# A change to a kernel

A Trainium2 kernel in raw Bass. Each change is traced through the code before it is run; then its result is given, and at the end why.

## The inputs

From the reference program:

~~~python
kernel_name = 'mk_gnn_preln_d1_gnn_r8_a548f8'
~~~

The reference program's inputs, by name, type and shape:

~~~text
x: float32 [6250, 256]
src: int32 [206250]
dst: int32 [206250]
edge_attr_32: float32 [206250, 32]
L0_gnn_W_n2m: float32 [128, 256]
L0_gnn_W_r2m: float32 [128, 32]
L0_gnn_Wl: float32 [128, 128]
L0_gnn_bl: float32 [128]
L0_gnn_Wr: float32 [128, 128]
L0_gnn_br: float32 [128]
L0_gnn_We: float32 [128, 128]
L0_gnn_att: float32 [8, 16]
L0_gnn_bias: float32 [128]
L0_gnn_W_m2n: float32 [256, 128]
~~~

## The kernel

This version passes the check below. Parts that the changes do not touch are left out, as marked.

~~~python
from contextlib import ExitStack
import numpy as np
import concourse.bass as bass
from concourse import mybir
FP32, BF16, I32 = mybir.dt.float32, mybir.dt.bfloat16, mybir.dt.int32
ALU, ACT, AX = mybir.AluOpType, mybir.ActivationFunctionType, mybir.AxisListType
P = 128
N, D_NODE, D_MSG, D_RBF, HEADS = 6250, 256, 128, 32, 8
D_HEAD = D_MSG // HEADS
E = 206250
TILES = 4
GROUP = TILES * P
SPLIT = 2
PIECE = GROUP // SPLIT
PT = TILES // SPLIT
PIECES = -(-E // PIECE)
OVERLAP = PIECES * PIECE - E
WINDOWS = -(-N // P)
LAST_ROWS = N - (WINDOWS - 1) * P
STEPS = -(-(PIECES + WINDOWS - 1) // SPLIT)
PARTS = 3
HC = D_HEAD + 2
MSG = HEADS * HC
CNT = MSG + 1
AGG = CNT + D_RBF
BIG = 2.0 ** 100
FAR = -2.0 ** 99
NO_NODE = 1 << 20
NO_ROW = WINDOWS * P
EPS = 1e-5
SLOPE = 0.2
RING = 24
SRING = 8
MRING = 3
UNROLL = 48
BATCH = 8
BATCHES = -(-STEPS // BATCH)
MASK_ROWS = BATCHES * BATCH
WALK = SPLIT * MASK_ROWS
META_ROWS = WALK - (WINDOWS - 1)
CHUNKS = -(-MASK_ROWS // P)
LAG = BATCH + 9
ROWS = BATCH * HEADS
SEQ = 2 * SPLIT * BATCH + 1
MASK = PIECE + 1
FIRST = MASK
LAST = FIRST + PIECE
MASKS = LAST + PIECE + 3
XCHUNKS = 6
WRING = 4
FB = 7
FBATCH = WINDOWS // FB
assert FB * FBATCH == WINDOWS
def sweep(eng, start, lo, hi, end, ring, unroll):
    rounds = (hi - lo) // unroll
    for k in range(start, lo):
        yield k, k % ring, k // ring
    with eng.Fori(0, rounds) as b:
        for i in range(lo, lo + unroll):
            yield b * unroll + i, i % ring, b * (unroll // ring) + i // ring
    for k in range(lo + rounds * unroll, end):
        yield k, k % ring, k // ring
def inside(j, count):
    return not isinstance(j, int) or 0 <= j < count
def one(k):
    return slice(k, k + 1) if isinstance(k, int) else bass.DynSlice(k, 1)
def entries(nc, engine, tab, k, top):
    at_k = slice(SPLIT * k, SPLIT * k + SPLIT) if isinstance(k, int) else bass.DynSlice(SPLIT * k, SPLIT)
    _, values = nc.values_load_multi_w_load_instructions(
        tab[0:1, at_k], engines=[engine], min_val=0, max_val=top,
        skip_runtime_bounds_check_because="the prologue counts the walk's windows and edges within these bounds")
    return values
def parts_of(parts, w, i):
    return parts[:, one(w), i].rearrange("p a d -> p (a d)")
def settled(eng, value):
    return value if isinstance(value, int) else eng.snap(eng.to_reg(value))
def high(words):
    return words.bitcast(BF16).rearrange("p (c two) -> p c two", two=2)[:, :, 1]
def at(tile, w):
    if isinstance(w, int):
        return tile[:, w]
    return tile[:, bass.DynSlice(w, 1), :].rearrange("p a d -> p (a d)")
def gat_kernel(nc, x, src, dst, edge_attr, W_n2m, W_r2m, Wl, bl, Wr, br, We, att, bias, W_m2n, out):
    xl_table = nc.dram_tensor("xl_table", (WINDOWS * P + 1, D_MSG), FP32, kind="Internal").ap()
    meta_dram = nc.dram_tensor("meta_dram", (META_ROWS, 3, PIECE), I32, kind="Internal").ap()
    slot_dram = nc.dram_tensor("slot_dram", (MASK_ROWS, GROUP), BF16, kind="Internal").ap()
    masks_dram = nc.dram_tensor("masks_dram", (WALK, MASKS), BF16, kind="Internal").ap()
    with ExitStack() as ctx:
        def sb(name, shape, dt=FP32):
            return ctx.enter_context(nc.sbuf_tensor(name, shape, dt))
# ... lines 91 to 106 left out
        banks = ctx.enter_context(nc.psum_tensor("banks", [P, 8, 512], FP32))
# ... lines 108 to 116 left out
def prologue(nc, banks, xl_table, meta_dram, slot_dram, masks_dram, inputs,
             xr_parts, ident, ident16, ones, iota_n, node_of, att_bc, att_pad, Wc, Wc2, W_outT,
             bias_col, minus_slot, src_tab, win_tab, edge_tab):
    x, src, dst, W_n2m, W_r2m, Wl, bl, Wr, br, We, att, bias, W_m2n = inputs
    full_w = WINDOWS - 1
    xc = full_w // XCHUNKS
    full_p = PIECES - 1
    real = PIECE - OVERLAP
    with ExitStack() as ctx:
        def sb(name, shape, dt=FP32):
            return ctx.enter_context(nc.sbuf_tensor(name, shape, dt))
        def sem(name):
            return ctx.enter_context(nc.semaphore(name))
        x_sb = sb("x_sb", [P, WINDOWS, D_NODE])
# ... lines 131 to 133 left out
        rows = sb("rows", [P, CHUNKS, SPLIT, 3, PIECE], I32)
        pads = rows[0:META_ROWS - PIECES, 0, 0]
        keys = sb("keys", [P, CHUNKS, GROUP + 2])
        slots16 = sb("slots16", [P, CHUNKS, GROUP], BF16)
        minus_rows = sb("minus_rows", [P, 2, GROUP])
        src_rows = sb("src_rows", [P, 2, GROUP])
        masks_b = sb("masks_b", [P, CHUNKS, SPLIT, MASKS], BF16)
# ... lines 141 to 151 left out
        plus_base = sb("plus_base", [P, CHUNKS * SPLIT])
        minus_base = sb("minus_base", [P, CHUNKS * SPLIT])
# ... lines 154 to 179 left out
        x_in = [sem(f"x_in{i}") for i in range(XCHUNKS + 1)]
# ... lines 181 to 184 left out
        rows_in = [sem(f"rows_in{i}") for i in range(CHUNKS)]
        ones_ready, ident_zero, ident_ready, iotas_int, iotas_ready, pads_ready, x_tail_zero, far_ready = map(
            sem, ("ones_ready", "ident_zero", "ident_ready", "iotas_int", "iotas_ready", "pads_ready",
                  "x_tail_zero", "far_ready"))
        root_ready, ident16_ready, wT_done, wT_ready, w_prod, w_copied = map(
            sem, ("root_ready", "ident16_ready", "wT_done", "wT_ready", "w_prod", "w_copied"))
        ends_set, runs_ready, starts_ready, firsts_ready, masks_ready = map(
            sem, ("ends_set", "runs_ready", "starts_ready", "firsts_ready", "masks_ready"))
        halo_set, head_set, pad_set, att_placed, w2_set, w2_ready = map(
            sem, ("halo_set", "head_set", "pad_set", "att_placed", "w2_set", "w2_ready"))
        lasts_ready, lasts_spread, counted, clipped, first_ready, begun_ready, walk_spread, walk_done, \
            tabs_ready = map(sem, ("lasts_ready", "lasts_spread", "counted", "clipped", "first_ready",
                                   "begun_ready", "walk_spread", "walk_done", "tabs_ready"))
        col_set, col_ready, base_ready, piece_ready, keys_ready, conv_ready, slots_ready, tab_done, tab_copied = map(
# ... lines 199 to 201 left out
            sem, ("bn_done", "mv_done", "var_done", "std_done", "rstd_done", "shift_done"))
        h_ready, hT_done, hT_ready, proj_done, lr_ready, hi_ready, rest_ready, mid_ready, lo_ready = map(
            sem, ("h_ready", "hT_done", "hT_ready", "proj_done", "lr_ready", "hi_ready", "rest_ready", "mid_ready",
                  "lo_ready"))
        ctx.callback(nc.all_engine_barrier, sems_to_clear=range(x_in[0].num, lo_ready.num + 1))
        block = ctx.enter_context(nc.Block())
        hT_ps, proj_ps = [banks[:, i] for i in (0, 1)], [banks[:, i] for i in (2, 3)]
        wps, cps = [banks[:, i] for i in (4, 5)], [banks[:, i] for i in (6, 7)]
        col_ps = banks[:, 7, WALK // 2:WALK // 2 + CHUNKS * SPLIT]
        tab_ps = [banks[:, i].rearrange("p (t r) -> p t r", t=TILES) for i in range(4)]
        n_weights = 5 + TILES + 5
        n_meta = 10
        masks_made = [5 + 5 * i for i in range(CHUNKS * SPLIT)]
        masks_sent = [14 + 10 * c for c in range(CHUNKS)]
        chunk_rows = [min(P, MASK_ROWS - c * P) for c in range(CHUNKS)]
# ... lines 217 to 219 left out
        def _(sp):
# ... lines 221 to 225 left out
            sp.dma_start(meta_dram[full_p, 1, 0:OVERLAP].rearrange("(k a) -> k a", a=1),
                         bass.AP(dst.tensor, E - real, [[0, OVERLAP], [1, 1]])).then_inc(meta_out, 16)
            sp.wait_ge(pads_ready, 2)
            sp.dma_start(meta_dram[PIECES:META_ROWS], pads).then_inc(meta_out, 16)
            for i in (0, 2):
                sp.dma_start(meta_dram[full_p:PIECES, i, 0:OVERLAP], pads[0:1, i, 0:OVERLAP]).then_inc(meta_out, 16)
            xw = x[0:full_w * P, :].rearrange("(w p) d -> p w d", p=P)
            for c in range(XCHUNKS):
                sp.dma_start(x_sb[:, c * xc:(c + 1) * xc, :], xw[:, c * xc:(c + 1) * xc, :]).then_inc(x_in[c], 16)
            sp.wait_ge(x_tail_zero, 1)
            sp.dma_start(x_sb[0:LAST_ROWS, full_w, :], x[full_w * P:N, :]).then_inc(x_in[XCHUNKS], 16)
            sp.wait_ge(halo_set, 2)
            sp.wait_ge(keys_ready, CHUNKS * SPLIT)
            r, c = chunk_rows[-1], CHUNKS - 1
            for to, of, there, here in ((0, GROUP, 0, 1), (GROUP + 1, 1, 1, 0)):
                for n, chunks in ((P, slice(0, c)), (r, slice(c, CHUNKS))):
                    sp.dma_start(keys[here:n - there, chunks, to:to + 1], keys[there:n - here, chunks, of:of + 1],
                                 allow_slow_non_contiguous=True).then_inc(halo_in, 16)
            sp.dma_start(keys[0:1, 1:CHUNKS, 0:1], keys[P - 1:P, 0:c, GROUP:GROUP + 1],
                         allow_slow_non_contiguous=True).then_inc(halo_in, 16)
            sp.dma_start(keys[P - 1:P, 0:c, GROUP + 1:], keys[0:1, 1:CHUNKS, 1:2],
                         allow_slow_non_contiguous=True).then_inc(halo_in, 16)
            for c, r in enumerate(chunk_rows):
                sp.wait_ge(slots_ready, c + 1)
                sp.dma_start(slot_dram[c * P:c * P + r], slots16[0:r, c]).then_inc(slots_out, 16)
            sp.wait_ge(far_ready, 3)
            sp.dma_start(xl_table[NO_ROW:NO_ROW + 1, :], far_row[:]).then_inc(far_out, 16)
            for w in range(WINDOWS):
                sp.wait_ge(lr_ready, w + 1)
                sp.dma_start(xl_table[w * P:(w + 1) * P, :], lr_sb[:, w % WRING, 0:D_MSG]).then_inc(lr_out[w % WRING], 16)
                if w in masks_sent:
                    c = masks_sent.index(w)
                    r = chunk_rows[c]
                    sp.wait_ge(masks_ready, (c + 1) * SPLIT)
                    sp.dma_start(masks_dram[c * P * SPLIT:(c * P + r) * SPLIT].rearrange("(k q) m -> k q m", q=SPLIT),
                                 masks_b[0:r, c]).then_inc(masks_out, 16)
            sp.wait_ge(masks_out, 16 * CHUNKS)
            sp.wait_ge(far_out, 16)
            sp.wait_ge(slots_out, 16 * CHUNKS)
            sp.wait_ge(meta_out, 16 * n_meta)
            for s in range(WRING):
                sp.wait_ge(lr_out[s], 16 * (-(-(WINDOWS - s) // WRING)))
        @block.gpsimd
        def _(pool):
            nc.gpsimd.memset(ones[:], 1.0).then_inc(ones_ready, 1)
            nc.gpsimd.memset(ident[:], 0.0).then_inc(ident_zero, 1)
            nc.gpsimd.memset(x_sb[:, full_w, :], 0.0).then_inc(x_tail_zero, 1)
            nc.gpsimd.memset(pads[:, 0], NO_ROW).then_inc(pads_ready, 1)
            nc.gpsimd.memset(pads[:, 1:3], NO_NODE).then_inc(pads_ready, 1)
            nc.gpsimd.memset(keys[:, :, 0:1], -float(NO_NODE)).then_inc(halo_set, 1)
            nc.gpsimd.memset(keys[:, :, GROUP + 1:GROUP + 2], -float(NO_NODE)).then_inc(halo_set, 1)
            nc.gpsimd.iota(iota_ni[:], pattern=[[1, P]], base=0, channel_multiplier=0).then_inc(iotas_int, 1)
            nc.gpsimd.iota(iota_si, pattern=[[1, WALK]], base=0, channel_multiplier=0).then_inc(iotas_int, 1)
            nc.gpsimd.iota(iota_wi[:], pattern=[[0, 1]], base=0, channel_multiplier=1).then_inc(iotas_int, 1)
            nc.gpsimd.iota(entry_ci[:], pattern=[[SPLIT * P, CHUNKS], [1, SPLIT]], base=0, channel_multiplier=SPLIT
                           ).then_inc(iotas_int, 1)
            nc.gpsimd.memset(of_head[:], 1.0).then_inc(head_set, 1)
            nc.gpsimd.memset(att_pad[:], 0.0).then_inc(pad_set, 1)
            pool.wait_ge(head_set, 1)
            nc.gpsimd.affine_select(out=of_head[:], in_=of_head[:], compare_op=ALU.is_ge, fill=0.0, base=0,
                                    pattern=[[-D_HEAD, HEADS]], channel_multiplier=1).then_inc(head_set, 1)
            pool.wait_ge(head_set, 2)
            nc.gpsimd.affine_select(out=of_head[:], in_=of_head[:], compare_op=ALU.is_ge, fill=0.0, base=D_HEAD - 1,
                                    pattern=[[D_HEAD, HEADS]], channel_multiplier=-1).then_inc(head_set, 1)
            pool.wait_ge(ident_zero, 1)
            nc.gpsimd.affine_select(out=ident[:], in_=ident[:], compare_op=ALU.not_equal, fill=1.0, base=0,
                                    pattern=[[-1, P]], channel_multiplier=1).then_inc(ident_ready, 1)
            pool.wait_ge(ident_ready, 1)
            nc.gpsimd.tensor_copy(ident16[:], ident[:]).then_inc(ident16_ready, 1)
            pool.wait_ge(piece_ready, 2)
            pool.wait_ge(meta_out, 16 * n_meta)
            for c, r in enumerate(chunk_rows):
                for q in range(SPLIT):
                    i = c * SPLIT + q
                    pool.indirect_dma_start(out=rows[0:r, c, q].rearrange("p i e -> p (i e)"), out_offset=None,
                                            in_=meta_dram.rearrange("g i e -> g (i e)"),
                                            in_offset=bass.IndirectOffsetOnAxis(ap=piece_col[0:r, i:i + 1], axis=0)
                                            ).then_inc(rows_in[c], 16)
            for w, s, r in sweep(pool, 0, WRING, WINDOWS - 2, WINDOWS + 2, WRING, WRING):
                if inside(w, WINDOWS):
                    pool.wait_ge(lr_ready, w + 1)
                    nc.gpsimd.tensor_copy(parts_of(xr_parts, w, 0), lr_sb[:, s, D_MSG:]).then_inc(hi_ready, 1)
                if inside(w - 1, WINDOWS):
                    pool.wait_ge(rest_ready, w)
                    nc.gpsimd.tensor_copy(parts_of(xr_parts, w - 1, 1), rest[:, (s - 1) % WRING]).then_inc(mid_ready, 1)
                if inside(w - 2, WINDOWS):
                    pool.wait_ge(mid_ready, w - 1)
                    nc.gpsimd.tensor_tensor(parts_of(xr_parts, w - 2, 2), rest[:, (s - 2) % WRING],
                                            parts_of(xr_parts, w - 2, 1), ALU.subtract).then_inc(lo_ready, 1)
        @block.scalar
        def _(act):
            act.dma_start(lasts_i[0:1, 0:full_p], dst[0:full_p * PIECE].rearrange("(g k) -> k g", k=PIECE)[
                PIECE - 1:PIECE, :], allow_slow_non_contiguous=True).then_inc(lasts_in, 16)
            act.dma_start(lasts_i[0:1, full_p:PIECES], dst[E - 1:E].rearrange("(a k) -> a k", a=1)
                          ).then_inc(lasts_in, 16)
            act.dma_start(W1[:], W_n2m).then_inc(weights_in, 16)
            for i, w in enumerate((Wl, Wr, We)):
                act.dma_start(Wlre[:, i], w).then_inc(weights_in, 16)
            for t in range(TILES):
                act.dma_start(Wr2m[:, t], W_r2m).then_inc(weights_in, 16)
            act.dma_start(Wout[:], W_m2n.rearrange("(c p) m -> p c m", p=P)).then_inc(weights_in, 16)
            act.dma_start(lr_row[0:1, 0:D_MSG], bl.rearrange("(a k) -> a k", a=1)).then_inc(weights_in, 16)
            act.dma_start(lr_row[0:1, D_MSG:], br.rearrange("(a k) -> a k", a=1)).then_inc(weights_in, 16)
            act.dma_start(att_row[0:1, :].rearrange("a (h d) -> a h d", h=HEADS),
                          att.rearrange("(a h) d -> a h d", a=1)).then_inc(weights_in, 16)
            act.dma_start(bias_col[:], bias.rearrange("(p a) -> p a", a=1)).then_inc(weights_in, 16)
            act.dma_start(att_col[:], att.rearrange("h (d a) -> (h d) a", a=1)).then_inc(weights_in, 16)
            act.wait_ge(ones_ready, 1)
            nc.scalar.activation(root[:], ones[:, 0:1], ACT.Sqrt).then_inc(root_ready, 1)
            act.wait_ge(wT_done, 5)
            nc.scalar.activation(WlreT[:].rearrange("p i d -> p (i d)"), wps[0][:, 0:3 * P], ACT.Copy).then_inc(wT_ready, 1)
            nc.scalar.activation(W_outT[:], wps[1][:, 0:2 * P], ACT.Copy).then_inc(wT_ready, 1)
            act.wait_ge(w_prod, 7)
            nc.scalar.activation(Wall[:].rearrange("p b d -> p (b d)"), wps[0], ACT.Copy).then_inc(w_copied, 1)
            nc.scalar.activation(Wc[:], wps[1][:, 0:D_MSG], ACT.Copy).then_inc(w_copied, 1)
            nc.scalar.activation(att_bc[:], wps[1][:, D_MSG:2 * D_MSG], ACT.Copy).then_inc(w_copied, 1)
            nc.scalar.activation(lr_bias[:], wps[1][:, 2 * D_MSG:4 * D_MSG], ACT.Copy).then_inc(w_copied, 1)
            for c, r in enumerate(chunk_rows):
                act.wait_ge(keys_ready, (c + 1) * SPLIT)
                nc.scalar.activation(slots16[0:r, c], keys[0:r, c, 1:GROUP + 1], ACT.Copy).then_inc(slots_ready, 1)
                act.wait_ge(tab_done, c + 1)
                for i, tab in enumerate((minus_slot, src_tab)):
                    to = tab[:, c * P * TILES:(c * P + r) * TILES].rearrange("p (r t) -> p t r", t=TILES)
                    nc.scalar.activation(to, tab_ps[c % 2 * 2 + i][:, :, 0:r], ACT.Copy).then_inc(tab_copied, 1)
            act.wait_ge(var_done, 1)
            nc.scalar.activation(std[:], var_eps[:], ACT.Sqrt).then_inc(std_done, 1)
            act.wait_ge(shift_done, 1)
            for w, s, _ in sweep(act, -2, WRING, WINDOWS - 2, WINDOWS, WRING, WRING):
                if inside(w + 2, WINDOWS):
                    if inside(w, WINDOWS):
                        act.wait_ge(hT_done, w + 1)
                    nc.scalar.activation(h[:, s % 2], at(x_sb, w + 2), ACT.Relu, bias=shift[:, one(w + 2)],
                                         scale=rstd[:, one(w + 2)]).then_inc(h_ready, 1)
                if inside(w + 1, WINDOWS):
                    act.wait_ge(hT_done, w + 2)
# ... lines 361 to 365 left out
        def _(pe):
# ... lines 367 to 394 left out
                             start=True, stop=True).then_inc(w_prod, 1)
            nc.tensor.matmul(wps[1][:, D_MSG:2 * D_MSG], ones[0:1, :], att_row[:], start=True, stop=True
                             ).then_inc(w_prod, 1)
            nc.tensor.matmul(wps[1][:, 2 * D_MSG:4 * D_MSG], ones[0:1, :], lr_row[:], start=True, stop=True
                             ).then_inc(w_prod, 1)
            for c, r in enumerate(chunk_rows):
                pe.wait_ge(conv_ready, (c + 1) * (SPLIT + 1))
                if c >= 2:
                    pe.wait_ge(tab_copied, 2 * (c - 1))
                for t in range(TILES):
                    i, q = divmod(t, SPLIT)
                    for n, of in enumerate((minus_rows, src_rows)):
                        mm = nc.tensor.transpose(tab_ps[c % 2 * 2 + n][:, t, 0:r],
                                                 of[0:r, c % 2, q * PIECE + i:(q + 1) * PIECE:PT], ident[0:r, 0:r])
                mm.then_inc(tab_done, 1)
            pe.wait_ge(w_copied, 4)
            w_of = Wall[:].rearrange("p b r -> p (b r)")
            pe.wait_ge(tab_copied, 2 * CHUNKS)
            for w, s, _ in sweep(pe, -1, WRING, WINDOWS - 2, WINDOWS, WRING, WRING):
                if inside(w + 1, WINDOWS):
# ... lines 415 to 429 left out
        def _(dve):
            def stats(c):
                for w in range(c * xc, (c + 1) * xc if c < XCHUNKS - 1 else WINDOWS):
                    if w % xc == 0:
                        dve.wait_ge(x_in[w // xc], 16)
                    if w == full_w:
                        dve.wait_ge(x_tail_zero, 1)
                    nc.vector.bn_stats(bn[:, w], x_sb[:, w]).then_inc(bn_done, 1)
                    if w:
                        dve.wait_ge(bn_done, w)
                        nc.vector.bn_aggr(mv[:, w - 1], bn[:, w - 1]).then_inc(mv_done, 1)
# ... lines 441 to 446 left out
            dve.wait_ge(iotas_ready, 4)
            nc.vector.tensor_scalar(bound_w[:], node_of[:], float(P), None, ALU.mult).then_inc(iotas_ready, 1)
            dve.wait_ge(lasts_in, 32)
            nc.vector.tensor_copy(lasts, lasts_i).then_inc(lasts_ready, 1)
            dve.wait_ge(iotas_ready, 5)
            part = PIECES // 2
            for i in (0, 1):
                dve.wait_ge(lasts_spread, i + 1)
                nc.vector.tensor_scalar(below[:, i * part:(i + 1) * part], cps[i][0:WINDOWS, 0:part],
                                        bound_w[0:WINDOWS], None, ALU.is_lt).then_inc(counted, 1)
            dve.wait_ge(counted, 2)
            nc.vector.reduce_sum(count[:], below[:], AX.X).then_inc(counted, 1)
            dve.wait_ge(counted, 3)
            nc.vector.tensor_scalar(first[:], count[:], float(PIECES - 1), None, ALU.min).then_inc(clipped, 1)
            dve.wait_ge(clipped, 1)
            nc.vector.tensor_tensor(first_entry[:], first[:], node_of[0:WINDOWS], ALU.add).then_inc(first_ready, 1)
            dve.wait_ge(first_ready, 1)
            nc.vector.tensor_scalar(begun[:], iota_s[:], first_entry[:], None, ALU.is_ge).then_inc(begun_ready, 1)
            dve.wait_ge(walk_spread, 1)
            dve.wait_ge(col_set, 1)
            for ps, cols in col_parts:
                nc.vector.tensor_scalar(win_col[ps, cols], col_ps[ps, cols], -1.0, None, ALU.add).then_inc(col_ready, 1)
            dve.wait_ge(col_ready, 2)
            nc.vector.tensor_tensor(piece_col[:], entry_col[:], win_col[:], ALU.subtract).then_inc(piece_ready, 2)
            nc.vector.tensor_scalar(plus_base[:], win_col[:], float(P), None, ALU.mult).then_inc(base_ready, 1)
            nc.vector.tensor_scalar(minus_base[:], win_col[:], -float(P), None, ALU.mult).then_inc(base_ready, 1)
            stats(0)
            for i in (0, 1):
                nc.vector.tensor_scalar(walk[0:1, 0, i * WALK // 2:(i + 1) * WALK // 2], cps[i][0:1, 0:WALK // 2],
                                        -1.0, None, ALU.add).then_inc(walk_done, 1)
            dve.wait_ge(walk_done, 2)
            nc.vector.tensor_copy(win_tab[:], walk[0:1, 0]).then_inc(tabs_ready, 1)
            nc.vector.tensor_tensor(walk[0:1, 1], iota_s[0:1, :], walk[0:1, 0], ALU.subtract).then_inc(walk_done, 1)
            dve.wait_ge(walk_done, 3)
            nc.vector.tensor_scalar(edge_tab[:], walk[0:1, 1], float(PIECE), float(E - PIECE), ALU.mult, ALU.min
                                    ).then_inc(tabs_ready, 1)
            stats(1)
            dve.wait_ge(base_ready, 2)
            for c, r in enumerate(chunk_rows):
                dve.wait_ge(rows_in[c], 16 * SPLIT)
                if c >= 2:
                    dve.wait_ge(tab_done, c - 1)
                for q in range(SPLIT):
                    i, e = c * SPLIT + q, slice(q * PIECE, (q + 1) * PIECE)
                    nc.vector.tensor_scalar(keys[0:r, c, 1 + q * PIECE:1 + (q + 1) * PIECE], rows[0:r, c, q, 1],
                                            minus_base[0:r, i:i + 1], None, ALU.add).then_inc(keys_ready, 1)
                    nc.vector.tensor_scalar(minus_rows[0:r, c % 2, e], rows[0:r, c, q, 2], -1.0,
                                            plus_base[0:r, i:i + 1], ALU.mult, ALU.add).then_inc(conv_ready, 1)
                nc.vector.tensor_copy(src_rows[0:r, c % 2].rearrange("p (q e) -> p q e", q=SPLIT), rows[0:r, c, :, 0]
                                      ).then_inc(conv_ready, 1)
                if c < CHUNKS - 1:
                    stats(2 + c)
            def masks_of(to, of, n):
                start = to[:, 0:MASK]
                nc.vector.tensor_tensor(start, of[:, 1:MASK + 1], of[:, 0:MASK], ALU.not_equal
                                        ).then_inc(runs_ready, 1)
                nc.vector.memset(to[:, FIRST:FIRST + 1], 0.0).then_inc(ends_set, 1)
                nc.vector.memset(to[:, LAST + PIECE - 1:MASKS], 0.0).then_inc(ends_set, 1)
                dve.wait_ge(runs_ready, n)
                nc.vector.tensor_scalar(start, start, -BIG, None, ALU.mult).then_inc(starts_ready, 1)
                dve.wait_ge(starts_ready, n)
                inner, back = start[:, 1:PIECE], start[:, PIECE - 1:0:-1]
                nc.vector.tensor_tensor_scan(to[:, FIRST + 1:FIRST + PIECE], inner, inner, 0.0, ALU.add, ALU.min
                                             ).then_inc(firsts_ready, 1)
                nc.vector.tensor_tensor_scan(to[:, LAST + PIECE - 2:LAST - 1:-1], back, back, 0.0, ALU.add, ALU.min
                                             ).then_inc(masks_ready, 1)
            stats(XCHUNKS - 1)
            dve.wait_ge(bn_done, WINDOWS)
            nc.vector.bn_aggr(mv[:, WINDOWS - 1], bn[:, WINDOWS - 1]).then_inc(mv_done, 1)
            dve.wait_ge(mv_done, WINDOWS)
            nc.vector.tensor_scalar(var_eps[:], mv[:, :, 1], EPS, None, ALU.add).then_inc(var_done, 1)
            dve.wait_ge(w_copied, 4)
            nc.vector.memset(Wc2[:], 0.0).then_inc(w2_set, 1)
# ... lines 520 to 525 left out
            nc.vector.tensor_scalar(att_pad[:, ROWS - HEADS:ROWS], of_head[:], att_col[:], None, ALU.mult
                                    ).then_inc(att_placed, 1)
            nc.vector.tensor_scalar(far_sign[:], att_row[:], 0.0, 2.0 * FAR, ALU.is_ge, ALU.mult).then_inc(far_ready, 1)
            dve.wait_ge(far_ready, 1)
            nc.vector.tensor_scalar(far_row[:], far_sign[:], -FAR, None, ALU.add).then_inc(far_ready, 2)
            dve.wait_ge(std_done, 1)
            nc.vector.reciprocal(rstd[:], std[:]).then_inc(rstd_done, 1)
            dve.wait_ge(rstd_done, 1)
            nc.vector.scalar_tensor_tensor(out=shift[:], in0=mv[:, :, 0], scalar=-1.0, in1=rstd[:],
                                           op0=ALU.mult, op1=ALU.mult).then_inc(shift_done, 1)
            for w in range(WINDOWS + 1):
                if w < WINDOWS:
# ... lines 538 to 556 left out
def edge_loop(nc, banks, xl_table, slot_dram, masks_dram, edge_attr,
              xr_parts, ident, ident16, ones, iota_n, node_of, att_pad, Wc2, minus_slot, src_tab, win_tab, edge_tab,
              acc):
    with ExitStack() as ctx:
        def sb(name, shape, dt=FP32):
            return ctx.enter_context(nc.sbuf_tensor(name, shape, dt))
        def sem(name):
            return ctx.enter_context(nc.semaphore(name))
# ... lines 565 to 601 left out
        FULL, GATHERED = SPLIT * 16, TILES * 16
# ... lines 603 to 612 left out
        SET_UP, ACC_PARTS = 4, 7
        TICK, Z = 3, 5
        first, last_turn = -2, STEPS + LAG + 1
        looped = (4 * BATCH - 1, STEPS - 2)
        FORTH, BACK, ENDS, CHAIN, SPREAD, RAISE, TURN, SCALE, RESCALE = 1, 2, 3, 4, 5, 6, 7, 8, 9
        def batch_at(s, r, piece):
            return None if (s - piece) % BATCH else r * (UNROLL // BATCH) + (s - piece) // BATCH - 1
        def has(b):
            return b is not None and inside(b, BATCHES)
        def by_head(row):
            return row.rearrange("o (d q) -> o d q", d=HEADS)
        def places(row):
            return by_head(row)[:, :, 1:SEQ].rearrange("o d (k e) -> o d k e", e=2)
        @block.sync
        def _(sp):
            for k, s, r in sweep(sp, 0, 4 * BATCH, STEPS, MASK_ROWS, UNROLL, UNROLL):
# ... lines 629 to 642 left out
                for h in range(SPLIT):
                    at_row = h * ROWS + s % BATCH * HEADS
                    sp.dma_start(masks[at_row:at_row + HEADS, at_m],
                                 masks_dram[one(SPLIT * k + h)].broadcast_to([HEADS, MASKS])).then_inc(masks_in[at_m], 16)
        @block.gpsimd
        def _(pool):
            for k in range(STEPS):
                if k >= RING:
                    pool.wait_ge(msg_ready, TICK * (k - RING + 1))
                for t in range(TILES):
                    e = TILES * k + t
                    pool.indirect_dma_start(out=xl_g[:, k % RING, t], out_offset=None, in_=xl_table,
                                            in_offset=bass.IndirectOffsetOnAxis(ap=src_tab[:, e:e + 1], axis=0)
                                            ).then_inc(gathers[k % RING], 16)
# ... lines 657 to 749 left out
        def _(act):
            for k, s, r in sweep(act, first, *looped, last_turn, UNROLL, UNROLL):
# ... lines 752 to 756 left out
                if has(b):
# ... lines 758 to 763 left out
                    else:
                        nc.scalar.activation(factor[:], factor_ps, ACT.Copy).then_inc(factor_ready, 1)
                m = s - LAG + 1
                if inside(k - LAG + 1, STEPS):
                    if inside(k - LAG, STEPS):
                        act.wait_ge(oh_ready, TICK * (k - LAG + 1))
                    for t in range(TILES):
                        nc.scalar.activation(distance[:, t], iota_n[:], ACT.Abs,
                                             bias=minus_slot[:, one(TILES * (k - LAG + 1) + t)]).then_inc(dist_ready, 1)
                    act.wait_ge(dist_ready, TILES * (k - LAG + 2))
                    if inside(k - LAG - 1, STEPS):
# ... lines 775 to 777 left out
                if inside(k, STEPS):
                    for h in range(SPLIT):
                        act.wait_ge(z_done, Z * k + (2, Z)[h])
                        if inside(k - 1, STEPS):
                            act.wait_ge(u_ready, Z * (k - 1) + (2, Z)[h])
                        nc.scalar.activation(relu[:, h], z_ps[h], ACT.Relu, scale=1.0 - SLOPE).then_inc(relu_ready, 2 + h)
                if inside(k + 1, STEPS):
                    act.wait_ge(rbfT_done, k + 2)
                    nc.scalar.activation(rbfT[:, (s + 1) % 2], rbfT_ps, ACT.Copy).then_inc(rbfT_ready, 1)
                if inside(k - LAG + 1, STEPS):
                    nc.scalar.activation(msg[:, m % 2, :, CNT:AGG].rearrange("p (i h) k -> p i h k", i=PT),
# ... lines 789 to 791 left out
                if has(b):
                    act.wait_ge(ends_done, b + 1)
                    for i, row in ((0, seq_in[:]), (2, seq_cut[:, 0:HEADS * SEQ])):
                        nc.scalar.activation(places(row), ends_ps[:, i:i + 2].rearrange("o e (d k) -> o d k e", d=HEADS),
                                             ACT.Copy).then_inc(seq_ready, 1)
                b = batch_at(s, r, SPREAD)
                if has(b):
                    act.wait_ge(fall_ready, b + 1)
                    nc.scalar.activation(shrink[:], fall[:], ACT.Exp).then_inc(shrink_ready, 1)
                    act.wait_ge(back_done, b + 1)
                    nc.scalar.activation(ends[:], ends_back, ACT.Copy).then_inc(ends_ready, 1)
        @block.vector
        def _(dve):
            nc.vector.memset(msg[:, :, :, MSG:CNT], 1.0).then_inc(set_up, 1)
            nc.vector.memset(seq_max[:], -BIG).then_inc(set_up, 1)
            nc.vector.memset(seq_cut[:], -BIG).then_inc(set_up, 1)
            nc.vector.memset(seq_in[:], -BIG).then_inc(set_up, 1)
            dve.wait_ge(set_up, SET_UP)
            for k, s, r in sweep(dve, first, *looped, last_turn, UNROLL, UNROLL):
# ... lines 811 to 850 left out
                if inside(k - LAG + 1, STEPS):
# ... lines 852 to 858 left out
                    nc.vector.tensor_tensor(to[:, :, :, 0:D_HEAD],
                                            xl_g[:, m % RING].rearrange("p t (h d) -> p t h d", d=D_HEAD),
                                            w_ps[:, :, row].unsqueeze(3).broadcast_to([P, TILES, HEADS, D_HEAD]),
                                            ALU.mult).then_inc(msg_ready, TICK - 1)
                    nc.vector.tensor_copy(to[:, :, :, D_HEAD:HC], wm_ps[:, :, row]).then_inc(msg_ready, 1)
                if inside(k, STEPS):
                    for h in range(SPLIT):
# ... lines 866 to 872 left out
                if has(b):
                    par, at_m = (s - FORTH) // BATCH % 2 ^ 1, ((s - FORTH) // BATCH - 1) % MRING
                    rounds = r * (UNROLL // BATCH // MRING) + ((s - FORTH) // BATCH - 1) // MRING + 1
                    dve.wait_ge(L_done, min(b * BATCH + BATCH, STEPS) if isinstance(b, int) else b * BATCH + BATCH)
                    dve.wait_ge(masks_in[at_m], rounds * BATCH * SPLIT * 16)
                    nc.vector.tensor_tensor_scan(forth[:], masks[:, at_m, 0:PIECE], LT_ps[par], -BIG, ALU.add, ALU.max
                                                 ).then_inc(forth_done, 1)
                b = batch_at(s, r, BACK)
                if has(b):
                    at_m = ((s - BACK) // BATCH - 1) % MRING
                    dve.wait_ge(forth_done, b + 1)
                    nc.vector.tensor_tensor_scan(run_max[:, ::-1], masks[:, at_m, PIECE:0:-1], forth[:, ::-1], -BIG,
                                                 ALU.add, ALU.max).then_inc(run_done, 1)
                b = batch_at(s, r, CHAIN)
                if has(b):
# ... lines 888 to 894 left out
                    nc.vector.tensor_tensor_scan(seq_max[:, par, ::-1], seq_cut[:, HEADS * SEQ:0:-1],
                                                 seq_forth[:, ::-1], -BIG, ALU.add, ALU.max).then_inc(seq_done, 1)
                    dve.wait_ge(seq_done, b + 1)
                    for e in (0, 1):
# ... lines 899 to 904 left out
                if has(b):
# ... lines 906 to 916 left out
                    nc.vector.scalar_tensor_tensor(out=last_max[:], in0=masks[:, at_m, 1:MASK], scalar=-1.0 / BIG,
                                                   in1=run_max[:], op0=ALU.mult, op1=ALU.mult).then_inc(last_ready, 1)
                b = batch_at(s, r, RESCALE)
                if has(b) and inside(b - 1, BATCHES):
# ... lines 921 to 925 left out
def finale(nc, banks, x, xl_table, xr_parts, ident, ident16, att_bc, Wc, W_outT, bias_col, acc, out):
    with ExitStack() as ctx:
        def sb(name, shape, dt=FP32):
            return ctx.enter_context(nc.sbuf_tensor(name, shape, dt))
        def sem(name):
            return ctx.enter_context(nc.semaphore(name))
        x_in = sb("x_in", [P, 2, FB, D_NODE])
# ... lines 933 to 970 left out
        def _(sp):
            def rows(table, b, n=FB):
                return table[b * (FB * P):b * (FB * P) + n * P, :].rearrange("(w p) d -> p w d", p=P)
            def load_x(b):
                whole = FB if b < FBATCH - 1 else FB - 1
                sp.dma_start(x_in[:, b % 2, 0:whole], rows(x, b, whole)).then_inc(x_loaded[b % 2], 16)
                if b == FBATCH - 1:
                    sp.dma_start(x_in[0:LAST_ROWS, b % 2, FB - 1], x[N - LAST_ROWS:N, :]).then_inc(tail_loaded, 16)
            for b in (0, 1):
                sp.dma_start(xl_in[:, b], rows(xl_table, b)).then_inc(xl_loaded[b], 16)
            for b in (0, 1):
                load_x(b)
            for b in range(FBATCH):
                if b + 2 < FBATCH:
                    sp.wait_ge(own_done, b + 1)
                    sp.dma_start(xl_in[:, b % 2], rows(xl_table, b + 2)).then_inc(xl_loaded[b % 2], 16)
                sp.wait_ge(result_ready, 2 * (b + 1))
                whole = FB if b < FBATCH - 1 else FB - 1
                sp.dma_start(rows(out, b, whole), result[:, b % 2, 0:whole]).then_inc(written[b % 2], 16)
                if b + 2 < FBATCH:
                    load_x(b + 2)
# ... lines 992 to 995 left out
        @block.gpsimd
        def _(pool):
            nc.gpsimd.memset(meanT[:], 0.0).then_inc(meanT_zero, 1)
        @block.tensor
# ... lines 1000 to 1058 left out
            def heads(ap):
                return ap.rearrange("p w (h d) -> p w h d", h=HEADS)
            def spread(ap):
                return ap.unsqueeze(3).broadcast_to([P, FB, HEADS, D_HEAD])
            def of(b):
                return acc[:, b * FB:(b + 1) * FB]
            def sums_of(b):
                return of(b)[:, :, 0:MSG].rearrange("p w (h c) -> p w h c", c=HC)
# ... lines 1067 to 1083 left out
            def results(b):
                for half, (lo, hi) in enumerate(halves):
                    dve.wait_ge(y_done, 2 * b + half + 1)
                    if half == 0:
                        dve.wait_ge(x_loaded[b % 2], (b // 2 + 1) * 16)
                        if b >= 2:
                            dve.wait_ge(written[b % 2], (b // 2) * 16)
                    if half and b == FBATCH - 1:
                        dve.wait_ge(tail_loaded, 16)
                    nc.vector.tensor_tensor(result[:, b % 2, lo:hi], y_ps[:, lo:hi], x_in[:, b % 2, lo:hi], ALU.add
                                            ).then_inc(result_ready, 1)
# ... lines 1095 to 1144 left out
_INS = ["x", "src", "dst", "edge_attr_32"] + ["L0_gnn_" + n for n in (
    "W_n2m", "W_r2m", "Wl", "bl", "Wr", "br", "We", "att", "bias", "W_m2n")]
def kernel(**inputs):
    import concourse.bacc as bacc
    from concourse.bass_utils import run_bass_kernel_spmd as run
    nc = bacc.Bacc("TRN2", target_bir_lowering=False, num_devices=1)
    arrays, args = {}, []
    for name in _INS:
        a = np.ascontiguousarray(inputs[name])
        arrays[f"in_{name}"] = a
        args.append(nc.dram_tensor(f"in_{name}", a.shape, mybir.dt.from_np(a.dtype), kind="ExternalInput").ap())
    args.append(nc.dram_tensor("out_0", (N, D_NODE), FP32, kind="ExternalOutput").ap())
    gat_kernel(nc, *args)
    return run(nc, [arrays], core_ids=[0]).results[0]["out_0"]
~~~

## The check

Each version is built for the chip and then run in the instruction-level simulator with its race detector on. The run must end, and the outputs must be finite and agree with the reference within bounds. A version can fail by a data race, a semaphore race, a deadlock, NaN or inf, wrong values, a read of memory that it has not written, or a refusal by the build. The simulator fills memory that was never written with NaN and refuses most reads of bytes that still belong to an earlier tile. The race detector takes semaphore waits and drains, with what follows from them, as order. Queue order serves between TensorE's matmuls and transposes, except in the row-tile case below; on another engine it does not order a compute instruction's write after an earlier compute instruction's read, whatever the distance. It also counts as data races, when nothing orders them, two engines on one PSUM bank and 32-partition quadrant, reads included; two matmuls from different row tiles of one tiling mode into one bank and quadrant; and two Pool instructions in which different Q7 cores both read or both write the same 16 partitions, the cores being counted from each operand's start partition. A wait on an engine's compute instruction covers its earlier compute instructions. Most reads of SBUF or PSUM bytes last written under another tensor's name are refused, padding included.

## Change 1, to the kernel above

~~~diff
--- before.py
+++ after.py
@@ -188,8 +188,7 @@
                   "x_tail_zero", "far_ready"))
         root_ready, ident16_ready, wT_done, wT_ready, w_prod, w_copied = map(
             sem, ("root_ready", "ident16_ready", "wT_done", "wT_ready", "w_prod", "w_copied"))
-        ends_set, runs_ready, starts_ready, firsts_ready, masks_ready = map(
-            sem, ("ends_set", "runs_ready", "starts_ready", "firsts_ready", "masks_ready"))
+        runs_ready, masks_ready, src_ready = map(sem, ("runs_ready", "masks_ready", "src_ready"))
         halo_set, head_set, pad_set, att_placed, w2_set, w2_ready = map(
             sem, ("halo_set", "head_set", "pad_set", "att_placed", "w2_set", "w2_ready"))
         lasts_ready, lasts_spread, counted, clipped, first_ready, begun_ready, walk_spread, walk_done, \
@@ -205,6 +204,7 @@
                   "lo_ready"))
         ctx.callback(nc.all_engine_barrier, sems_to_clear=range(x_in[0].num, lo_ready.num + 1))
         block = ctx.enter_context(nc.Block())
+        xw = x[0:full_w * P, :].rearrange("(w p) d -> p w d", p=P)
         hT_ps, proj_ps = [banks[:, i] for i in (0, 1)], [banks[:, i] for i in (2, 3)]
         wps, cps = [banks[:, i] for i in (4, 5)], [banks[:, i] for i in (6, 7)]
         col_ps = banks[:, 7, WALK // 2:WALK // 2 + CHUNKS * SPLIT]
@@ -229,8 +229,7 @@
             sp.dma_start(meta_dram[PIECES:META_ROWS], pads).then_inc(meta_out, 16)
             for i in (0, 2):
                 sp.dma_start(meta_dram[full_p:PIECES, i, 0:OVERLAP], pads[0:1, i, 0:OVERLAP]).then_inc(meta_out, 16)
-            xw = x[0:full_w * P, :].rearrange("(w p) d -> p w d", p=P)
-            for c in range(XCHUNKS):
+            for c in range(XCHUNKS // 2, XCHUNKS):
                 sp.dma_start(x_sb[:, c * xc:(c + 1) * xc, :], xw[:, c * xc:(c + 1) * xc, :]).then_inc(x_in[c], 16)
             sp.wait_ge(x_tail_zero, 1)
             sp.dma_start(x_sb[0:LAST_ROWS, full_w, :], x[full_w * P:N, :]).then_inc(x_in[XCHUNKS], 16)
@@ -246,7 +245,7 @@
             sp.dma_start(keys[P - 1:P, 0:c, GROUP + 1:], keys[0:1, 1:CHUNKS, 1:2],
                          allow_slow_non_contiguous=True).then_inc(halo_in, 16)
             for c, r in enumerate(chunk_rows):
-                sp.wait_ge(slots_ready, c + 1)
+                sp.wait_ge(slots_ready, (c + 1) * SPLIT)
                 sp.dma_start(slot_dram[c * P:c * P + r], slots16[0:r, c]).then_inc(slots_out, 16)
             sp.wait_ge(far_ready, 3)
             sp.dma_start(xl_table[NO_ROW:NO_ROW + 1, :], far_row[:]).then_inc(far_out, 16)
@@ -256,7 +255,7 @@
                 if w in masks_sent:
                     c = masks_sent.index(w)
                     r = chunk_rows[c]
-                    sp.wait_ge(masks_ready, (c + 1) * SPLIT)
+                    sp.wait_ge(masks_ready, (c + 1) * SPLIT * 3)
                     sp.dma_start(masks_dram[c * P * SPLIT:(c * P + r) * SPLIT].rearrange("(k q) m -> k q m", q=SPLIT),
                                  masks_b[0:r, c]).then_inc(masks_out, 16)
             sp.wait_ge(masks_out, 16 * CHUNKS)
@@ -301,6 +300,17 @@
                                             in_=meta_dram.rearrange("g i e -> g (i e)"),
                                             in_offset=bass.IndirectOffsetOnAxis(ap=piece_col[0:r, i:i + 1], axis=0)
                                             ).then_inc(rows_in[c], 16)
+            pool.wait_ge(base_ready, 2)
+            for c, r in enumerate(chunk_rows):
+                pool.wait_ge(rows_in[c], 16 * SPLIT)
+                for q in range(SPLIT):
+                    i = c * SPLIT + q
+                    nc.gpsimd.tensor_scalar(keys[0:r, c, 1 + q * PIECE:1 + (q + 1) * PIECE], rows[0:r, c, q, 1],
+                                            minus_base[0:r, i:i + 1], None, ALU.add).then_inc(keys_ready, 1)
+                if c >= 2:
+                    pool.wait_ge(tab_done, c - 1)
+                nc.gpsimd.tensor_copy(src_rows[0:r, c % 2].rearrange("p (q e) -> p q e", q=SPLIT), rows[0:r, c, :, 0]
+                                      ).then_inc(src_ready, 1)
             for w, s, r in sweep(pool, 0, WRING, WINDOWS - 2, WINDOWS + 2, WRING, WRING):
                 if inside(w, WINDOWS):
                     pool.wait_ge(lr_ready, w + 1)
@@ -318,6 +328,9 @@
                 PIECE - 1:PIECE, :], allow_slow_non_contiguous=True).then_inc(lasts_in, 16)
             act.dma_start(lasts_i[0:1, full_p:PIECES], dst[E - 1:E].rearrange("(a k) -> a k", a=1)
                           ).then_inc(lasts_in, 16)
+            def load_x(c):
+                act.dma_start(x_sb[:, c * xc:(c + 1) * xc, :], xw[:, c * xc:(c + 1) * xc, :]).then_inc(x_in[c], 16)
+            load_x(0)
             act.dma_start(W1[:], W_n2m).then_inc(weights_in, 16)
             for i, w in enumerate((Wl, Wr, We)):
                 act.dma_start(Wlre[:, i], w).then_inc(weights_in, 16)
@@ -330,6 +343,8 @@
                           att.rearrange("(a h) d -> a h d", a=1)).then_inc(weights_in, 16)
             act.dma_start(bias_col[:], bias.rearrange("(p a) -> p a", a=1)).then_inc(weights_in, 16)
             act.dma_start(att_col[:], att.rearrange("h (d a) -> (h d) a", a=1)).then_inc(weights_in, 16)
+            for c in range(1, XCHUNKS // 2):
+                load_x(c)
             act.wait_ge(ones_ready, 1)
             nc.scalar.activation(root[:], ones[:, 0:1], ACT.Sqrt).then_inc(root_ready, 1)
             act.wait_ge(wT_done, 5)
@@ -341,8 +356,18 @@
             nc.scalar.activation(att_bc[:], wps[1][:, D_MSG:2 * D_MSG], ACT.Copy).then_inc(w_copied, 1)
             nc.scalar.activation(lr_bias[:], wps[1][:, 2 * D_MSG:4 * D_MSG], ACT.Copy).then_inc(w_copied, 1)
             for c, r in enumerate(chunk_rows):
-                act.wait_ge(keys_ready, (c + 1) * SPLIT)
-                nc.scalar.activation(slots16[0:r, c], keys[0:r, c, 1:GROUP + 1], ACT.Copy).then_inc(slots_ready, 1)
+                act.wait_ge(base_ready, 2)
+                act.wait_ge(rows_in[c], 16 * SPLIT)
+                if c >= 2:
+                    act.wait_ge(tab_done, c - 1)
+                for q in range(SPLIT):
+                    i, e = c * SPLIT + q, slice(q * PIECE, (q + 1) * PIECE)
+                    nc.scalar.activation(minus_rows[0:r, c % 2, e], rows[0:r, c, q, 2], ACT.Identity,
+                                         bias=plus_base[0:r, i:i + 1], scale=-1.0).then_inc(conv_ready, 1)
+                for q in range(SPLIT):
+                    i, e = c * SPLIT + q, slice(q * PIECE, (q + 1) * PIECE)
+                    nc.scalar.activation(slots16[0:r, c, e], rows[0:r, c, q, 1], ACT.Identity,
+                                         bias=minus_base[0:r, i:i + 1]).then_inc(slots_ready, 1)
                 act.wait_ge(tab_done, c + 1)
                 for i, tab in enumerate((minus_slot, src_tab)):
                     to = tab[:, c * P * TILES:(c * P + r) * TILES].rearrange("p (r t) -> p t r", t=TILES)
@@ -398,7 +423,8 @@
             nc.tensor.matmul(wps[1][:, 2 * D_MSG:4 * D_MSG], ones[0:1, :], lr_row[:], start=True, stop=True
                              ).then_inc(w_prod, 1)
             for c, r in enumerate(chunk_rows):
-                pe.wait_ge(conv_ready, (c + 1) * (SPLIT + 1))
+                pe.wait_ge(conv_ready, (c + 1) * SPLIT)
+                pe.wait_ge(src_ready, c + 1)
                 if c >= 2:
                     pe.wait_ge(tab_copied, 2 * (c - 1))
                 for t in range(TILES):
@@ -462,6 +488,7 @@
             nc.vector.tensor_tensor(first_entry[:], first[:], node_of[0:WINDOWS], ALU.add).then_inc(first_ready, 1)
             dve.wait_ge(first_ready, 1)
             nc.vector.tensor_scalar(begun[:], iota_s[:], first_entry[:], None, ALU.is_ge).then_inc(begun_ready, 1)
+            stats(0)
             dve.wait_ge(walk_spread, 1)
             dve.wait_ge(col_set, 1)
             for ps, cols in col_parts:
@@ -470,7 +497,6 @@
             nc.vector.tensor_tensor(piece_col[:], entry_col[:], win_col[:], ALU.subtract).then_inc(piece_ready, 2)
             nc.vector.tensor_scalar(plus_base[:], win_col[:], float(P), None, ALU.mult).then_inc(base_ready, 1)
             nc.vector.tensor_scalar(minus_base[:], win_col[:], -float(P), None, ALU.mult).then_inc(base_ready, 1)
-            stats(0)
             for i in (0, 1):
                 nc.vector.tensor_scalar(walk[0:1, 0, i * WALK // 2:(i + 1) * WALK // 2], cps[i][0:1, 0:WALK // 2],
                                         -1.0, None, ALU.add).then_inc(walk_done, 1)
@@ -480,37 +506,17 @@
             dve.wait_ge(walk_done, 3)
             nc.vector.tensor_scalar(edge_tab[:], walk[0:1, 1], float(PIECE), float(E - PIECE), ALU.mult, ALU.min
                                     ).then_inc(tabs_ready, 1)
-            stats(1)
-            dve.wait_ge(base_ready, 2)
-            for c, r in enumerate(chunk_rows):
-                dve.wait_ge(rows_in[c], 16 * SPLIT)
-                if c >= 2:
-                    dve.wait_ge(tab_done, c - 1)
-                for q in range(SPLIT):
-                    i, e = c * SPLIT + q, slice(q * PIECE, (q + 1) * PIECE)
-                    nc.vector.tensor_scalar(keys[0:r, c, 1 + q * PIECE:1 + (q + 1) * PIECE], rows[0:r, c, q, 1],
-                                            minus_base[0:r, i:i + 1], None, ALU.add).then_inc(keys_ready, 1)
-                    nc.vector.tensor_scalar(minus_rows[0:r, c % 2, e], rows[0:r, c, q, 2], -1.0,
-                                            plus_base[0:r, i:i + 1], ALU.mult, ALU.add).then_inc(conv_ready, 1)
-                nc.vector.tensor_copy(src_rows[0:r, c % 2].rearrange("p (q e) -> p q e", q=SPLIT), rows[0:r, c, :, 0]
-                                      ).then_inc(conv_ready, 1)
-                if c < CHUNKS - 1:
-                    stats(2 + c)
+            for c in range(1, XCHUNKS):
+                stats(c)
             def masks_of(to, of, n):
                 start = to[:, 0:MASK]
                 nc.vector.tensor_tensor(start, of[:, 1:MASK + 1], of[:, 0:MASK], ALU.not_equal
                                         ).then_inc(runs_ready, 1)
-                nc.vector.memset(to[:, FIRST:FIRST + 1], 0.0).then_inc(ends_set, 1)
-                nc.vector.memset(to[:, LAST + PIECE - 1:MASKS], 0.0).then_inc(ends_set, 1)
+                for at_run, key in ((FIRST, of[:, 1:2]), (LAST, of[:, PIECE:PIECE + 1])):
+                    nc.vector.tensor_scalar(to[:, at_run:at_run + PIECE], of[:, 1:PIECE + 1], key, -BIG,
+                                            ALU.not_equal, ALU.mult).then_inc(masks_ready, 1)
                 dve.wait_ge(runs_ready, n)
-                nc.vector.tensor_scalar(start, start, -BIG, None, ALU.mult).then_inc(starts_ready, 1)
-                dve.wait_ge(starts_ready, n)
-                inner, back = start[:, 1:PIECE], start[:, PIECE - 1:0:-1]
-                nc.vector.tensor_tensor_scan(to[:, FIRST + 1:FIRST + PIECE], inner, inner, 0.0, ALU.add, ALU.min
-                                             ).then_inc(firsts_ready, 1)
-                nc.vector.tensor_tensor_scan(to[:, LAST + PIECE - 2:LAST - 1:-1], back, back, 0.0, ALU.add, ALU.min
-                                             ).then_inc(masks_ready, 1)
-            stats(XCHUNKS - 1)
+                nc.vector.tensor_scalar(start, start, -BIG, None, ALU.mult).then_inc(masks_ready, 1)
             dve.wait_ge(bn_done, WINDOWS)
             nc.vector.bn_aggr(mv[:, WINDOWS - 1], bn[:, WINDOWS - 1]).then_inc(mv_done, 1)
             dve.wait_ge(mv_done, WINDOWS)
~~~

### Trace

1. Hunks in order.
- Semaphores: `ends_set`, `starts_ready`, `firsts_ready` go; `src_ready` comes.
- `xw` moves to the prologue's body; SP loads x chunks 3 to 5 only.
- SP's `slots_ready` threshold becomes `(c + 1) * SPLIT`, its `masks_ready` threshold `(c + 1) * SPLIT * 3`.
- Pool gains the `keys` and `src_rows` conversions, before its window sweep.
- ACT gains `load_x(0..2)`, makes `minus_rows`, and makes `slots16` from `rows` directly.
- PE waits on `conv_ready` at `(c + 1) * SPLIT` and on `src_ready` at `c + 1`.
- DVE: `stats(0)` moves up, the conversions leave, `stats(1..5)` run in a row, and `masks_of` is rewritten without scans or memsets on `masks_b`.

2. Constants. PIECES = 806, OVERLAP = 86, STEPS = 427, BATCHES = 54, MASK_ROWS = 432, WALK = 864, META_ROWS = 816, CHUNKS = 4, chunk_rows = 128, 128, 128, 48. PIECE = 256, so MASK = 257, FIRST = 257, LAST = 513, MASKS = 513 + 256 + 3 = 772.

3. Semaphores: is the clear still whole? `range(x_in[0].num, lo_ready.num + 1)` spans the created list, and `src_ready` sits inside it. Printed uses of the three removed names all leave with `masks_of`. Closed on the printed lines.

4. x loads: is each chunk loaded once, on its own semaphore? ACT issues c = 0, 1, 2; SP issues 3, 4, 5 and the tail. Each increments its own `x_in[c]` by 16. `stats` waits when `w % xc == 0` with xc = 8: w = 0, 8, ..., 40, then w = 48 on `x_in[6]`, whose DMA follows `x_tail_zero`. Counts agree.

5. Does moving `stats(0)` earlier cause a cycle? It waits on `x_in[0]`, a DMA that ACT issues with no wait before it. `begun_ready` is incremented before `stats(0)`, so PE's spreading is not held. The order of w over all stats calls is still 0..48, so `dve.wait_ge(bn_done, w)` and the final wait for 49 hold.

6. Pool conversions. `pool.wait_ge(base_ready, 2)` covers `plus_base` and `minus_base`, both incremented once by DVE in order. `pool.wait_ge(rows_in[c], 16 * SPLIT)` = 32 covers both indirect DMAs of the chunk. Operands are SBUF only: int32 `rows` of [r, 256], fp32 scalar `minus_base[0:r, i:i+1]`, fp32 out. The Trainium skill's PSUM page says GpSimd cannot touch PSUM; none is touched here. Every operand starts at partition 0, so each Q7 core meets only its own partitions. The halo memsets take columns 0 and 513; the new writes take 1..512.

7. WAR on the two-slot buffers. `src_rows[0:r, c % 2]`: at c = 2 Pool waits `tab_done` >= 1, and PE increments that on the last of chunk 0's eight transposes; at c = 3, >= 2. `minus_rows` on ACT has the same wait, and ACT has also waited `tab_done` c + 1 in its previous trip. That line orders both.

8. Deadlock among Pool, ACT and PE? c = 0: Pool gives `src_ready` 1, ACT gives `conv_ready` 2, PE passes and gives `tab_done` 1, ACT copies to `tab_copied` 2. c = 2: PE waits `conv_ready` 6, `src_ready` 3 and `tab_copied` 2; Pool needs `tab_done` 1, already given. c = 3: `tab_done` 2 and `tab_copied` 4, available from chunk 1. ACT reaches the loop after `w_copied` work that awaits PE products only, and `base_ready` comes from DVE before `stats(1)`. No cycle on printed lines; PE's lines 367 to 394 are left out.

9. ACT values. `minus_rows` = -rows + plus_base through Identity with scale -1 and a [r, 1] bias, matching the old mult then add. `slots16` = rows + minus_base rounded to bf16, the same as the old copy of `keys`. ACT increments `slots_ready` twice per chunk and SP waits 2, 4, 6, 8. ScalarE's affine is one FMA in fp32 per the Trainium skill's ScalarE page; these integers stay far under 2^24.

10. `keys` for the masks: SP waits `keys_ready` 8 before the halo DMAs, and Pool increments exactly 4 * 2 = 8. The call of `masks_of` and its wait are left out; halos are needed there, so a wait on `halo_in` would carry Pool's writes too.

11. Mask values. The old FIRST scan held 0 until the first change and at most -BIG after it. The new one gives -BIG where a key differs from the piece's first key. Dst is carried sorted in pieces, the padded start of piece 805 repeats `dst[E - real]`, and pad pieces are all NO_NODE, so the supports agree. LAST mirrors this with key 256. `masks_ready` counts two run masks and the scaled start: 3 per call, 6 per chunk, matching `(c + 1) * SPLIT * 3`. The start's in-place scaling follows `dve.wait_ge(runs_ready, n)`. The scalar `key` is a [r, 1] fp32 operand on the same quadrant, legal beside an immediate.

12. Coverage of `masks_b`. Old writes: start 0..256, `memset` at FIRST, scan 258..512, scan 513..767, and `memset(to[:, LAST + PIECE - 1:MASKS], 0.0)` on 768..771. New writes: 0..256, `FIRST:FIRST + PIECE` = 257..512, `LAST:LAST + PIECE` = 513..768. Who writes 769..771? No printed line does: the removed memset was their only printed writer.

13. Who reads them? SP sends `masks_b[0:r, c]` whole, all 772 columns, to `masks_dram`: three bf16 elements per row and q that nothing wrote. Edge-loop loads then broadcast `masks_dram[one(SPLIT * k + h)]` with MASKS columns into `masks`. Printed uses of `masks` stop at columns 0..256, so the values may never reach arithmetic; the uses of FIRST and LAST are left out. The DMA's read itself still happens on every schedule, first at w = 14 for chunk 0. The check lists a read of memory not written as a failure and fills such bytes with NaN. A memset of these columns in left-out lines would be redundant beside the old one, and no such line is shown.

14. Weighing. Semaphore counts, WAR orders and operand kinds close. The surviving fault is the padding columns 769..771 of `masks_b`, read by SP's DMA with no writer, certain on every schedule. It is a read of never-written memory, ahead of any NaN in an output, since printed arithmetic avoids those columns. The remaining doubt is whether a plain copy of padding is refused. The forecast is a failure as an unwritten read at the first masks DMA.

Verdict before the run: it reads memory that it has not written, or goes out of bounds (chance of passing: 23 in 100).

### Result

The version read memory that it had not written, or went out of bounds.

~~~text
RuntimeError: Attempt to read data for sbuf tensor masks_b (id: 31) accessed memory that's partially uninitialized
~~~

## Trying a fix

Steps 12 and 13 already found it: `masks_b` in the message is the tensor that SP sends whole, and its columns 769 to 771 lost their only printed writer with the removed memset. Each `masks_of` call must write them again, counted before SP's wait.

~~~diff
--- before.py
+++ after.py
@@ -256,5 +256,5 @@
                     c = masks_sent.index(w)
                     r = chunk_rows[c]
-                    sp.wait_ge(masks_ready, (c + 1) * SPLIT * 3)
+                    sp.wait_ge(masks_ready, (c + 1) * SPLIT * 4)
                     sp.dma_start(masks_dram[c * P * SPLIT:(c * P + r) * SPLIT].rearrange("(k q) m -> k q m", q=SPLIT),
                                  masks_b[0:r, c]).then_inc(masks_out, 16)
@@ -516,4 +516,5 @@
                     nc.vector.tensor_scalar(to[:, at_run:at_run + PIECE], of[:, 1:PIECE + 1], key, -BIG,
                                             ALU.not_equal, ALU.mult).then_inc(masks_ready, 1)
+                nc.vector.memset(to[:, LAST + PIECE:MASKS], 0.0).then_inc(masks_ready, 1)
                 dve.wait_ge(runs_ready, n)
                 nc.vector.tensor_scalar(start, start, -BIG, None, ALU.mult).then_inc(masks_ready, 1)
~~~

The four writes of a call now cover columns 0 to 771 without overlapping, apart from the ordered scaling of the start. The memset begins at 769, so it leaves the run mask alone. Each call adds 4 to `masks_ready`, and SP waits for 8, 16, 24 and 32. The main new risk is a left-out wait that counts `masks_ready`; a second fault hidden behind this early stop, in the moved conversions or the edge loop, is the larger doubt. A pass is likely. Chance of passing: 84 in 100.

The patched version passed the check.

The run confirms the cause, and SP's waits are met; that each chunk has two calls of `masks_of` rests on left-out lines. The patched version was not run on a chip. The patch cures the fault: the bytes are written before SP reads them. It gives up one removed memset per call, back on DVE. "Each `masks_of` call must write them again" is too strong: one memset of these columns over all of `masks_b`, waited for before the first masks DMA, would do as well.

## Why change 1 failed

The check's own rule decides it: a plain DMA copy may not read memory that was never written, padding included. Before the change, `nc.vector.memset(to[:, LAST + PIECE - 1:MASKS], 0.0)` protected these bytes. Its `ends_set` increment came before the call's `masks_ready` on the same engine, so SP's wait covered it.

On a chip (not run) the DMA would carry stale bytes. The printed reads of `masks` stop at column 256, but the uses of `FIRST` and `LAST` in the edge loop are left out, so harm is not settled.

The trace in hindsight. Steps 12 and 13 decided it, and their column numbers hold when recounted.

Step 10 rested on left-out lines for the call of `masks_of` and its halo wait. Step 8 left PE's unseen lines open. Step 11 assumed that `dst` is sorted.

The result settles step 14's doubt: a plain copy of padding is refused. The patched version leaves the mask values, `keys` and the conversions as the change made them and passes the check, so those parts hold in the simulator.

To carry over. When a memset or scan that fills a buffer is replaced by slice writes, add up the columns written against the buffer's full width. Then look for any instruction or DMA that still reads a column left unwritten, such as a copy of the whole row with its padding.
